# A change to a kernel

A Trainium2 kernel in Tile. Each change is traced through the code before it is run; then its result is given, and at the end why.

## The inputs

The reference program's inputs, by name, type and shape:

~~~text
x: float32 [8, 256, 512]
fside_S2_0: float32 [256]
ctx_2048: float32 [8, 256, 512]
mask_BxSx4224_bf0: bool [8, 256, 1056]
L0_attn_Wq: float32 [512, 512]
L0_attn_Wk: float32 [128, 512]
L0_attn_Wv: float32 [128, 512]
L0_attn_Wo: float32 [512, 512]
L0_attn_lambda_q1: float32 [16]
L0_attn_lambda_k1: float32 [16]
L0_attn_lambda_q2: float32 [16]
L0_attn_lambda_k2: float32 [16]
L0_attn_ln_w: float32 [32]
L0_xattn_k: float32 [32, 512]
L0_ffn_gate_up_proj: float32 [8, 704, 512]
L0_ffn_down_proj: float32 [8, 512, 352]
L0_ffn_router_w: float32 [8, 512]
L1_attn_w_qkv: float32 [1536, 512]
L1_attn_w_o: float32 [512, 512]
L1_xattn_wq: float32 [512, 512]
L1_xattn_wk: float32 [512, 512]
L1_xattn_wv: float32 [512, 512]
L1_xattn_wo: float32 [512, 512]
L1_ffn_W_gate: float32 [16, 512]
L1_ffn_W_qkv: float32 [1536, 512]
~~~

## The kernel

This version passes the check below. Parts that the changes do not touch are left out, as marked.

~~~python
import math
from bisect import insort
from contextlib import ExitStack
import concourse.bass as bass
import concourse.tile as tile
from concourse import mybir
from concourse._compat import with_exitstack
from concourse.masks import make_identity
F32 = mybir.dt.float32
BF16 = mybir.dt.bfloat16
AF = mybir.ActivationFunctionType
ALU = mybir.AluOpType
AX = mybir.AxisListType
PSUM = bass.MemoryType.PSUM
P = 128
B, S, D = 8, 256, 512
NT = B * S // P
TPG = 4
NG = NT // TPG
GT = TPG * P
KB = D // P
# ... lines 22 to 24 left out
LAMBDA_INIT = 0.8 - 0.6 * math.exp(-0.3 * 12)
# ... lines 26 to 28 left out
E, FF = 8, 352
# ... lines 30 to 33 left out
ROWS = B * S + P
# ... lines 35 to 37 left out
VB = 64
SETTLE = KB
EARLY = B - 3
NV = (NT - TPG) * P // VB + H1
@with_exitstack
def decoder_kernel(ctx: ExitStack, tc: tile.TileContext, a: dict, out: bass.AP):
# ... lines 44 to 47 left out
    const = ctx.enter_context(tc.tile_pool(name="const", bufs=1))
    small = ctx.enter_context(tc.tile_pool(name="small", bufs=4))
    def x_tiles(pool):
        return [pool.tile([P, D], F32, tag=f"x{t}", name=f"x{t}") for t in range(NT)]
    rt = ctx.enter_context(tc.tile_pool(name="m_rt", bufs=1))
    x = []
    x_first = ExitStack()
    x.extend(x_tiles(x_first.enter_context(tc.tile_pool(name="xa", bufs=1))))
# ... lines 56 to 69 left out
    dram = ctx.enter_context(tc.tile_pool(name="dram", bufs=1, space=bass.MemoryType.DRAM))
    filters = dram.tile([NH, P, KPAD], F32, tag="filters", name="filters")
    xd = dram.tile([NT, P, D], F32, tag="xd", name="xd")
    xs = dram.tile([E * ROWS, D], F32, tag="xs", name="xs")
# ... lines 74 to 77 left out
    sorted_x = dram.tile([NV * VB, D], F32, tag="sorted_x", name="sorted_x")
# ... lines 79 to 89 left out
    def evacuate(dst, src):
        flip[0] ^= 1
        if flip[0]:
            nc.scalar.copy(dst, src)
        else:
            nc.vector.tensor_copy(dst, src)
    def wait_for(ins, name, reason):
        tc.add_manual_dep(
            ins,
            name,
            mybir.DependencyInfo(mybir.DependencyClass.Sync, mybir.DependencyReason.DATA),
            reason=reason,
        )
    def load_w(slot, at, src, cols, behind=None):
        view = slot[:, at : at + KB * cols].rearrange("p (k c) -> p k c", k=KB)
        ins = nc.sync.dma_start(out=view, in_=src.rearrange("(k p) c -> p k c", p=P))
        if behind:
            wait_for(ins.ins, behind, "not among the tokens' transfers")
# ... lines 108 to 112 left out
    def moments(mv, src, behind=None):
        st = small.tile([P, 6], F32, tag="bn_st", name="bn_st")
        ins = nc.vector.bn_stats(out=st, in_=src)
        if behind:
            wait_for(ins.ins, behind, "not in front of what TensorE waits for")
# ... lines 118 to 133 left out
    def project(ps, lhsT, rhs, n=KB):
        for k in range(n):
            nc.tensor.matmul(ps, lhsT=lhsT(k), rhs=rhs(k), start=(k == 0), stop=(k == n - 1))
    def columns_by_block(ps, dst, w, n, rhs):
# ... lines 138 to 145 left out
        nc.scalar.copy(dst, ps)
    def sum_of_blocks(dst, pt, parts):
        for i in range(pt.shape[1]):
            nc.tensor.transpose(pt[:, i, :], parts[:, i * P : (i + 1) * P], ident)
# ... lines 150 to 153 left out
    MM, TR = 0.86, 0.45
    def by_columns(ps, lhsT, rhs, start, stop):
        for s in range(4):
            cs = slice(32 * s, 32 * s + 32)
            nc.tensor.matmul(ps[cs], lhsT=lhsT[:, cs], rhs=rhs, start=start, stop=stop)
    def product_steps(tile, lhsT, rhs, done, cost=MM, wide=False):
        ps = []
        def step(k):
# ... lines 162 to 169 left out
            if k == KB - 1:
                done(ps[0])
        return [(cost, lambda k=k: step(k)) for k in range(KB)]
    def turned(pools, dst, src, tag="mm"):
        pt = pools.tile([P, KB, P], F32, tag=tag, name="pt")
        for k in range(KB):
            nc.tensor.transpose(pt[:, k, :], src[:, k * P : (k + 1) * P], ident)
        nc.scalar.copy(dst, pt)
    class Batches(list):
        def __getitem__(self, at):
# ... lines 180 to 190 stand in the diff
    def turned_group(work, pools, g, bufs=1):
        xT = []
        def step(ti):
            if ti == 0:
                xT.append(work.tile([P, KB, GT], F32, tag="xT", name="xT", bufs=bufs))
            turned(pools, xT[0][:, :, ti * P : (ti + 1) * P], x[g * TPG + ti])
        return xT, [(0, [(TR, lambda ti=ti: step(ti))]) for ti in range(TPG)]
# ... lines 198 to 201 left out
    class Pipeline:
        def __init__(self):
            self.steps = []
        def push(self, *stages):
            self.steps.append(list(stages))
            for step in reversed(self.steps):
                step.pop(0)()
            self.steps = [step for step in self.steps if step]
        def flush(self):
            while self.steps:
                for step in reversed(self.steps):
                    step.pop(0)()
                self.steps = [step for step in self.steps if step]
    def diff_attention(xh, ch):
        st0 = ctx.enter_context(ExitStack())
        wpool = st0.enter_context(tc.tile_pool(name="w_diff", bufs=1))
# ... lines 218 to 266 left out
        nc.scalar.activation(lam[:, 0:2], lam[:, 0:2], AF.Exp)
# ... lines 268 to 271 left out
        def prepare(work, pools, g, at, here):
# ... lines 273 to 275 left out
            xT, turns = turned_group(work, pools, g)
            batches = [slice(b * S, (b + 1) * S) for b in range(2)]
            def values(ti, ps=[]):
                if ti == 0:
                    ps.append(pools.tile([P, TPG, P], F32, tag="mm", name="ps_v"))
                for k in range(KB):
                    by_columns(
                        ps[-1][:, ti, :],
                        xT[0][:, k, ti * P : (ti + 1) * P],
# ... lines 285 to 288 left out
                if ti == TPG - 1:
                    nc.scalar.copy(v, ps.pop())
            values_steps = [(MM, lambda ti=ti: values(ti)) for ti in range(TPG)]
            def keys(tokens):
                def done(ps):
# ... lines 294 to 296 left out
                return product_steps(
                    lambda: pools.tile([P, n], F32, tag="mm", name="ps_k"),
                    lambda k: wk[:, k, :],
                    lambda k: xT[0][:, k, tokens],
                    done,
                    MM * n / GT,
                )
            if g:
                need = turns + [(0, values_steps), (0, keys(slice(0, GT)))]
            else:
                need = turns[:2] + [(0, keys(batches[0]))]
                need += [(3, steps) for _, steps in turns[2:]]
                need += [(8, keys(batches[1])), (9, values_steps)]
            for b, tokens in enumerate(batches):
                for c, first in enumerate((0, 1, 4, 5)):
                    block = feature_block(pools, qT, xT, wq, 0, c, HD0**-0.5, tokens)
                    need.append((8 * b + first, block))
            need.sort(key=lambda piece: piece[0])
            if g == NG - 1:
                for i in range(2):
                    load_context(work, i)
                for i in range(NT):
                    slot = 16 * g + 6 + i
                    at(slot - here, "fill", [(TR, lambda i=i: turn_context(work, pools, i))])
                for b in range(EARLY):
                    def turn_first(b=b):
                        turned(pools, xh[:, :, b, :], x[2 * b])
                    at(16 * g + 23 + b - here, "fill", [(TR, turn_first)])
            return (
                need,
                lambda rows, c, at, n: qT[rows, c // 4 * 2 + c % 2, at : at + n],
                lambda rows, c, at, n: kz[rows, c // 2 % 2, at : at + n],
# ... lines 329 to 335 left out
        def turn_context(work, pools, i):
# ... lines 337 to 341 left out
            turned(pools, c, cx.pop(i))
# ... lines 343 to 345 left out
        def gather(work, pools, at, yT, n, c, o, r):
# ... lines 347 to 357 left out
            def sums():
# ... lines 359 to 369 left out
                at(1, "mid", lambda: nc.scalar.copy(wide, rr.unsqueeze(2).broadcast_to([P, 8, 32])))
                at(1, "fill", [(TR / 2, lambda: scale(wide))])
            def scale(wide):
# ... lines 373 to 378 left out
                if k == 1:
                    last.extend(out_tile(work, pools, 2 * n + i, yT, at) for i in range(2))
                    for steps in last:
                        at(0, "fill", steps[: KB - 1])
                elif k == KB - 1:
                    for steps in last:
# ... lines 385 to 387 left out
        last = []
# ... lines 389 to 393 left out
        def finish(work, pools, t0, yT, at):
            cost = 2 * (0.4 + TR + KB * MM)
# ... lines 396 to 429 left out
            def roots(i, rr):
                def widen():
                    wide[i] = work.tile([P, H0, 32], F32, tag="wide", name="wide")
                    nc.scalar.copy(wide[i], rr.unsqueeze(2).broadcast_to([P, H0, 32]))
# ... lines 434 to 439 left out
                at(apart + 1, "fill", [(TR, lambda: scaled(i))])
# ... lines 441 to 456 left out
    def long_conv(router, load_experts, xh, ch, ps_t, meanwhile):
        skip = a["fside_S2_0"]
        with ExitStack() as st:
            work = st.enter_context(
                tc.tile_pool(name="c_work", bufs=2, side="right", reuse_waits="tile")
            )
            psum = st.enter_context(tc.tile_pool(name="c_ps", bufs=6, space=PSUM))
# ... lines 464 to 472 left out
            for h in range(NH):
                i, at = divmod(h * NHEAD, P)
                hs = slice(at, at + NHEAD)
# ... lines 476 to 543 left out
        at = pool.tile([P, m], F32, tag="fm_at", name="fm_at")
# ... lines 545 to 571 left out
    def experts(rt):
# ... lines 573 to 596 left out
        before = rt.tile([P, P], F32, tag="before", name="before")
# ... lines 598 to 622 left out
        def router(work, rows_late):
# ... lines 624 to 646 left out
            def route(ps_t, xv, half):
# ... lines 648 to 668 left out
                part = []
                def logits():
                    pt = ps_t.tile([P, PH // 2, P], F32, tag="tr", name="pt_r")
                    i, rows = part.pop()
                    sum_of_blocks(raw[:, i : i + PH // 2, :], pt, rows)
                def token_tile(i, pool):
# ... lines 675 to 690 left out
                    if (i + 1) % (PH // 2) == 0:
                        j = i + 1 - PH // 2
                        rows = pool.tile([P, D], F32, tag="rpart", name="rpart", bufs=1)
# ... lines 694 to 766 left out
        def block_table(ps_t, counts, half, until):
# ... lines 768 to 798 left out
                    nc.vector.tensor_tensor(nb, nb, tables["done"], ALU.subtract)
                return nb
            parts = [blocks_of("nb0", counts)] if half == 0 else [
# ... lines 802 to 804 left out
            if half == 1:
                nc.vector.tensor_tensor(parts[1], parts[1], parts[0], ALU.subtract)
# ... lines 807 to 818 left out
            for i, nb in enumerate(parts):
                last, end = end, t8(f"end{i}")
                if i:
                    nc.vector.tensor_tensor(end[:, 0:1], nb[:, 0:1], last[:, E - 1 :], ALU.add)
# ... lines 823 to 840 left out
            nc.vector.tensor_scalar(ex, ex, float(len(parts) * E - 1), None, ALU.min)
# ... lines 842 to 845 left out
            if half == 0:
                done = tables["done"] = t8("done")
                nc.vector.tensor_scalar(done, first, -1.0, float(NE), ALU.mult, ALU.add)
                nc.vector.tensor_scalar(done, done, 0.0, None, ALU.max)
                nc.vector.tensor_tensor(done, done, parts[0], ALU.min)
            else:
                for i in range(2):
# ... lines 853 to 861 left out
                    of = tables["done"]
                    if i:
                        nc.vector.tensor_tensor(parts[0], parts[0], of, ALU.add)
                        of = parts[0]
                    nc.vector.tensor_tensor(c, c, of.unsqueeze(1).broadcast_to(shape), ALU.mult)
# ... lines 867 to 878 left out
        def blocks(ps_t, buffers, late_tokens, meanwhile, homes, spare):
            with ExitStack() as st:
                late = st.enter_context(tc.tile_pool(name="m_dn", bufs=1, side="right", reuse_waits="tile"))
                work = st.enter_context(tc.tile_pool(name="m_work", bufs=2, side="right", reuse_waits="tile"))
                psum = st.enter_context(tc.tile_pool(name="m_ps", bufs=2, space=PSUM))
                xb, behind, turned_h, silu, adds = {}, [], [], {}, []
                why = "made on the chip by a minimum with the last one"
                def load(b):
# ... lines 887 to 903 left out
                    ins = nc.sync.dma_start(out=to, in_=xs[bass.ds(row, P), :])
                    if half == 0:
                        tc.declare_no_dep(
                            ins.ins,
                            group="dispatch1",
                            reason="all slots of these blocks are of tokens of the first half",
                        )
                        for name in sent:
                            wait_for(ins.ins, name, "the tokens of the first half")
# ... lines 913 to 923 left out
                xT = {}
                def turn(b):
                    xT[b] = work.tile([P, KB, P], F32, tag="xT", name="xT_b")
                    if b < NE:
                        turned(ps_t, xT[b], xb[b][2], "tr")
                    else:
                        transpose(ps_t, xT[b], xb[b][2])
                def gate_up(b, between=lambda: None):
                    e, row, _ = xb.pop(b)
                    x_b = xT.pop(b)
# ... lines 934 to 948 left out
                def turn_hidden():
                    b, e, row, h = behind.pop(0)
# ... lines 951 to 954 left out
                    nc.scalar.copy(hT[:, 0:2, :], pt[:, 0:2, :])
                    (nc.scalar.copy if b < NE else nc.vector.tensor_copy)(
# ... lines 957 to 959 left out
                def down():
                    b, e, row, hT = turned_h.pop(0)
# ... lines 962 to 971 left out
                    if b < NE:
                        nc.scalar.copy(y, po)
# ... lines 974 to 976 left out
                    if b >= NE + NF:
                        tc.declare_no_dep(
                            ins.ins, group="first tiles", reason="no rows of the first tiles in it"
                        )
                    return ins.ins.name
                def first_tile(t, name):
                    x[t] = homes[t]
                    ins = nc.sync.dma_start(out=x[t], in_=xd[t])
                    wait_for(ins.ins, name, "not among the blocks' first transfers")
                    y = (work.tile([P, D], F32, tag="rpart", name="y_1", bufs=1), spare)
                    for j in range(2):
                        ins = gathered(y[j], t, j)
                        tc.add_to_no_dep_group("first tiles", ins.ins)
                    arrived.append(ins.ins.name)
                    def add(name):
                        for j in range(2):
                            ins = weigh(t, j, y[j])
                            wait_for(ins.ins, name, "the rows should be there by then")
                        norm = norm_later(x[t], x[t])
                        def finish(name):
                            wait_for(norm().ins, name, "behind the root on GpSimd")
# ... lines 998 to 1046 left out
                count = nc.values_load(
# ... lines 1048 to 1050 left out
                    skip_runtime_bounds_check_because="a count of blocks",
# ... lines 1052 to 1077 left out
        def combine(t, buffers):
# ... lines 1079 to 1081 left out
            def load():
                ins = nc.sync.dma_start(out=x[t], in_=xd[t])
                if t > TPG + 1:
                    wait_for(ins.ins, arrived[t - 2], "the rows of an earlier tile")
# ... lines 1086 to 1093 left out
        return (before, ones), clear_slots, load_experts, load_gu_last, router, blocks, combine, wide
    def causal_attention(name, prepare, finish, upb=KB, gather=None):
        engines = {
            mybir.EngineType.PE,
            mybir.EngineType.DVE,
            mybir.EngineType.Activation,
            mybir.EngineType.Pool,
# ... lines 1101 to 1107 stand in the diff
            pools = st.enter_context(tc.tile_pool(name=f"{name}_ps", bufs=3, space=PSUM, reuse_waits="tile"))
            start = ExitStack()
            if name == "r":
                start.enter_context(
                    tc.manual_schedule(engines=engines - {mybir.EngineType.Pool})
# ... lines 1113 to 1118 stand in the diff
                n = work.tile([P, 2, 4, 32], BF16, tag=f"terms{i}", name="terms", bufs=1)
                nc.vector.memset(n, 0.0)
                terms.append(n)
            take = work.tile([P, upb], BF16, tag="take", name="take", bufs=1)
            with nc.allow_low_precision("zeros and ones"):
                nc.vector.tensor_reduce(
# ... lines 1125 to 1150 stand in the diff
                    in_=rows,
                    compare_op=ALU.is_ge,
                    fill=-FAR,
                    base=0,
                    pattern=[[0, 8], [-1, P]],
                    channel_multiplier=1,
# ... lines 1157 to 1171 left out
            def turn(n):
# ... lines 1173 to 1178 left out
                            rhs=ident_b,
                            start=True,
                            stop=True,
                        )
                negT[n] = work.tile([P, S], BF16, tag="negT", name="negT")
                nc.scalar.copy(negT[n], ps.rearrange("p i c -> p (i c)"))
# ... lines 1185 to 1196 stand in the diff
                            stop=False,
                        )
# ... lines 1199 to 1215 stand in the diff
                    compare_op=ALU.is_ge,
                    fill=0.0,
                    base=0,
                    pattern=[[0, 8], [1, P]],
                    channel_multiplier=-1,
                )
                if u < units - upb:
                    nc.gpsimd.tensor_tensor(p[:, 3], p[:, 1], p[:, 2], ALU.add)
            def products(u):
                g, b, c = unit(u)
                v = groups[g][2]
                p = pT.pop(u)
# ... lines 1228 to 1279 left out
            def happen(place):
                for f in events.pop((now[0], place), []):
                    f()
            def fill(budget):
                while budget > 0.3:
                    if not current:
                        if after and after[0][0] <= now[0]:
                            due[0] = units + 99
                            current.extend(after.pop(0)[1])
                        elif queue:
                            due[0], steps = queue.pop(0)
# ... lines 1291 to 1293 left out
                    c, f = current.pop(0)
# ... lines 1295 to 1301 left out
            def need(slot):
                spent = 0.0
                while (current and due[0] <= slot) or (queue and queue[0][0] <= slot):
                    while current:
                        c, f = current.pop(0)
                        f()
                        spent += c
                    if queue and queue[0][0] <= slot:
                        due[0], steps = queue.pop(0)
# ... lines 1311 to 1319 left out
            def sums(u):
# ... lines 1321 to 1323 left out
                def rest():
                    nonlocal per_batch
                    divided()
                    if (u - lag) % upb == upb - 1:
                        n = (u - lag) // upb
                        per_batch = finish(work, pools, 2 * n, yT.pop(n), at)
                return rest
            begin(0)
            need(0)
# ... lines 1333 to 1337 left out
            for u in range(units + lag + 2):
# ... lines 1339 to 1341 left out
                if u < units:
# ... lines 1343 to 1360 left out
                    left = fill(left + rate - short - MM) - need(u + 1)
# ... lines 1362 to 1367 left out
                else:
# ... lines 1369 to 1372 left out
                    left = fill(left + rate) - need(u + 1)
# ... lines 1374 to 1382 left out
    def feature_block(pools, r, xT, w, at, c, scale=1.0, tokens=slice(0, GT)):
        cs = slice(at + c * P, at + (c + 1) * P)
        n = tokens.stop - tokens.start
        return product_steps(
            lambda: pools.tile([P, n], F32, tag="mm", name="ps_f"),
            lambda k: w[:, k, cs],
            lambda k: xT[0][:, k, tokens],
# ... lines 1390 to 1392 left out
    def token_block(pools, xT, w, at, ti, done, wide=False):
        return product_steps(
            lambda: pools.tile([P, D], F32, tag="mm", name="ps_t"),
            lambda k: xT[0][:, k, ti * P : (ti + 1) * P],
            lambda k: w[:, k, at : at + D],
            done,
            wide=wide,
        )
    def out_block(pools, yT, i, w, done):
        return product_steps(
# ... lines 1403 to 1405 left out
            done,
# ... lines 1407 to 1409 left out
    def self_attention(w, wqkv, homes, arrive):
# ... lines 1411 to 1416 left out
        def prepare(work, pools, g, at, here):
# ... lines 1418 to 1420 left out
            xT, turns = turned_batches(work, pools, g)
# ... lines 1422 to 1426 left out
            def value(ti, slot):
                return slot, token_block(
                    pools, xT, wqkv, 2 * D, ti, lambda ps: nc.scalar.copy(v[:, ti, :], ps)
                )
            hold = {(1, 0): 5, (1, 1): 6}
            need = []
            for b in range(2):
                tokens = slice(b * S, (b + 1) * S)
                pieces = [(b * KB - (2 if g else 1), steps) for _, steps in turns[2 * b : 2 * b + 2]]
                for c in range(KB):
                    slot = b * KB + c
                    pieces.append(
                        (slot, feature_block(pools, qT, xT, wqkv, 0, c, HD1**-0.5, tokens))
                    )
                    pieces.append((slot, feature_block(pools, kT, xT, wqkv, D, c, 1.0, tokens)))
# ... lines 1442 to 1448 left out
                else:
                    need += pieces
            need.sort(key=lambda piece: piece[0])
# ... lines 1452 to 1456 left out
            return (
                need,
                lambda rows, c, at, n: qT[rows, c, at : at + n],
                lambda rows, c, at, n: kT[rows, c, at : at + n],
                lambda k, h: v[:, k, 32 * h : 32 * h + 32],
            )
        def finish(work, pools, t0, yT, at):
            for i in range(2):
                done = lambda ps, t=t0 + i: add_norm_later(work, t, ps, at)
                at(1, "fill", out_block(pools, yT, i, wo[0], done))
# ... lines 1467 to 1475 left out
    def seven_weights(work, w, eng, behind=None, keep=False):
        (a11, a12), (a21, a22) = quadrants(w)
        sums = [work.tile([P, 2, S], F32, tag="ws", name="ws", bufs=13) for _ in range(4 if keep else 3)]
        ins = eng.tensor_tensor(sums[0], a21, a22, ALU.add)
        if behind:
            wait_for(ins.ins, behind, "not beside the first tokens' sums")
# ... lines 1482 to 1487 left out
    def seven_tokens(work, xT):
        (b11, b21), (b12, b22) = quadrants(xT)
# ... lines 1490 to 1493 left out
        ins = nc.vector.tensor_tensor(t[:, 3], b21, t[:, 1], ALU.subtract)
        token_ends.append(ins.ins.name)
        return b11, b21, t[:, 1], t[:, 2], t[:, 3], t[:, 0], b22
    def seven_products(work, pools, weights, tokens, dst, token_major=False):
        def product(n):
            ps = pools.tile([P, 2, S], F32, tag="mm", name="ps_7")
            rows, cols = (tokens, weights) if token_major else (weights, tokens)
            for i in range(2):
                project(
                    ps[:, i, :],
                    lambda k: rows[n][:, k, i * P : (i + 1) * P],
                    lambda k: cols[n][:, k, :],
# ... lines 1506 to 1508 left out
        def part(name):
            return work.tile([P, 2, S], F32, tag=name, name=name, bufs=1)
        u2, u3 = part("u2"), part("u3")
        add = lambda out, ps, other: nc.vector.tensor_tensor(out, ps, other, ALU.add)
        nc.scalar.copy(u2, product(0))
# ... lines 1514 to 1517 left out
        ps = product(5)
# ... lines 1519 to 1521 left out
    def cross_attention(wq, wk, wv, wo):
        scale = D**-0.5
        def batch(work, pools, ps_s, n, qT, kT, v, cx, ctxT, yT):
            q0 = n % 2 * S
            sc, sm = [], []
            def scores():
                for i in range(2):
                    ps = ps_s.tile([P, 2 * S], F32, tag="sc", name="ps_x")
# ... lines 1530 to 1535 left out
                    sc.append(work.tile([P, 2 * S], F32, tag="sc", name="sc_x"))
                    sm.append(small.tile([P, 1], F32, tag="xsm", name="xsm", bufs=8))
                    nc.scalar.activation(sc[i], ps, AF.Exp, bias=mx, scale=scale, accum_out=sm[i])
                    nc.vector.reciprocal(sm[i], sm[i])
            def products():
                pT = work.tile([P, KB, S], F32, tag="pT", name="pT_x", bufs=1)
                for i in range(2):
                    pt = pools.tile([P, KB, P], F32, tag="mm", name="pt")
                    for k in range(KB):
                        nc.tensor.transpose(pt[:, k, :], sc[i][:, k * P : (k + 1) * P], ident)
# ... lines 1546 to 1548 left out
                    else:
                        nc.scalar.copy(dst, pt)
                for f in range(0, KB, 2):
                    po = pools.tile([P, 2, S], F32, tag="pv", name="po_x", bufs=2)
                    for i in range(2):
                        cols = slice((f + i) * P, (f + i + 1) * P)
                        project(
                            po[:, i, :],
                            lambda k: cx[:, k, cols] if k < 2 else v[:, q0 // P + k - 2, cols],
                            lambda k: pT[:, k, :],
                        )
                    nc.scalar.copy(yT[:, f : f + 2, q0 : q0 + S], po)
# ... lines 1561 to 1567 left out
            def out():
                for i in range(2):
                    at = slice(q0 + i * P, q0 + (i + 1) * P)
# ... lines 1571 to 1574 left out
            return scores, products, out, residual, norms
        with ExitStack() as st:
            work = st.enter_context(tc.tile_pool(name="x_work", bufs=2, reuse_waits="tile"))
            pools = st.enter_context(tc.tile_pool(name="x_ps", bufs=4, space=PSUM, reuse_waits="tile"))
            ps_s = st.enter_context(tc.tile_pool(name="x_pss", bufs=2, space=PSUM, reuse_waits="tile"))
            before = behind = None
            for g in range(NG):
# ... lines 1582 to 1588 left out
                xT = work.tile([P, KB, GT], F32, tag="xT", name="xT", bufs=1)
                for ti in range(TPG):
                    transpose(pools, xT[:, :, ti * P : (ti + 1) * P], x[g * TPG + ti], "mm")
                if g == 0:
                    wq7 = seven_weights(work, wq, nc.vector)
                x7 = seven_tokens(work, xT)
# ... lines 1595 to 1610 left out
                if behind:
                    o = work.tile([P, TPG, D], F32, tag="xT", name="o_x", bufs=1)
# ... lines 1613 to 1632 left out
    def routed_weights(w):
# ... lines 1634 to 1636 left out
        for k in range(KB):
            rows = a["L1_ffn_W_qkv"][k * P : (k + 1) * P, D:]
            for c in range(2):
                nc.sync.dma_start(
                    out=by_head.rearrange("(e p) (k c d) -> k c p e d", p=P, k=KB, c=2)[k, c],
                    in_=rows[:, c * D : (c + 1) * D].rearrange("p (e d) -> p e d", d=HD1),
                )
        return load_w(w, 0, a["L1_ffn_W_qkv"], 3 * D), w[:, g:]
    def routed_attention(wqkv, wg):
# ... lines 1646 to 1649 left out
        def token_turns(work, pools, g):
            xT, turns = turned_group(work, pools, g, bufs=NG)
            turned.append(xT)
            return turns
        def gate_steps(work, pools):
# ... lines 1655 to 1657 left out
            parts = {}
            gated.update(ind=ind, top=top)
            def product(g):
                parts[g] = work.tile([P, GT], F32, tag="gpart", name="gpart", bufs=2)
                columns_by_block(
                    pools.tile([P, GT], F32, tag="mm", name="ps_g"),
                    parts[g],
# ... lines 1665 to 1668 left out
            def total(g):
                pt = pools.tile([P, TPG, P], F32, tag="mm", name="pt_g")
                sum_of_blocks(gate[:, g * TPG : (g + 1) * TPG, :], pt, parts[g])
# ... lines 1672 to 1676 left out
            ], [(TR, lambda g=g: total(g)) for g in range(NG)]
        def sending(work, pools, at):
# ... lines 1679 to 1700 left out
            def place():
# ... lines 1702 to 1718 left out
                c = work.tile(many, F32, tag="gpart", name="c_n", bufs=2)
# ... lines 1720 to 1757 left out
            def send(i):
                ins = nc.gpsimd.indirect_dma_start(
                    out=sorted_x[:, :],
                    out_offset=bass.IndirectOffsetOnAxis(ap=slot[:, i : i + 1], axis=0),
                    in_=x[tiles[i]],
                    in_offset=None,
                )
                tc.declare_no_dep(ins.ins, group="own", reason="every token has its own slot")
                tc.add_to_no_dep_group("own", ins.ins)
                gone.append(ins.ins.name)
            return [(TR / 4, add_up)], [(TR, place)]
# ... lines 1769 to 1775 stand in the diff
                    w_of[j // 4] = nc.values_load_multi_w_load_instructions(
                        gated["which"][0:1, 2 * j : 2 * j + 8],
                        engines=(mybir.EngineType.SP,),
                        min_val=0,
                        max_val=(H1 - 1) * P,
                        skip_runtime_bounds_check_because=why,
                    )[1]
                if j % 8 < 4:
                    wb = work.tile([P, 2, KB, 2 * HD1], F32, tag="wb", name="wb", bufs=4)
                else:
                    wb = wqkv[:, j % 4, D : 2 * D].rearrange("p (i k c) -> p i k c", i=2, k=KB)
                for i in range(2):
                    e = w_of[j // 4][2 * (j % 4) + i]
                    nc.sync.dma_start(
# ... lines 1790 to 1805 stand in the diff
                for k in range(KB):
                    nc.tensor.transpose(pt[:, k, :], rows[j][0][:, k * P : (k + 1) * P], ident)
                nc.scalar.copy(cols[j], pt)
            ps = []
            def product(j):
                if j % 4 == 0:
                    ps.append(pools.tile([P, 4, 2 * HD1], F32, tag="mm", name="ps_kv"))
                xT, (_, wb) = cols.pop(j), rows.pop(j)
                for k in range(KB):
                    for s in range(4):
                        cs = slice(32 * s, 32 * s + 32)
                        nc.tensor.matmul(
                            ps[0][cs, j % 4, :],
                            lhsT=xT[:, k, cs],
                            rhs=wb[:, s // 2, k, :],
# ... lines 1821 to 1823 left out
                if j % 4 == 3:
                    kv = work.tile([P, 4, 2 * HD1], F32, tag="fm", name="kv_j")
                    nc.scalar.copy(kv, ps.pop())
# ... lines 1827 to 1837 left out
            return load, [(TR * 2, lambda j=j: step(j)) for j in range(n + 2)]
        def prepare(work, pools, g, at, here):
# ... lines 1840 to 1856 left out
            def keys_turned():
# ... lines 1858 to 1862 left out
                nc.scalar.copy(kT, pt.rearrange("p t q -> p (t q)"))
            def query(c):
                return feature_block(pools, qT, turned[g], wqkv, 0, c, HD1**-0.5)
            need = []
            if g == 0:
                turns = [token_turns(work, pools, i) for i in range(NG)]
                parts, totals = gate_steps(work, pools)
                adds, places = sending(work, pools, at)
                early = []
                for i in range(NG):
                    early += [step for _, steps in turns[i] for step in steps]
                    if i:
                        early += parts[i - 1]
                    if i > 1:
                        early.append(totals[i - 2])
                q0 = query(0)
                early += q0[:2] + parts[NG - 1] + q0[2:3] + totals[NG - 2 :] + q0[3:]
                early += query(1) + query(2) + adds
                rest = query(3)
                keys = [
                    token_block(pools, turned[0], wqkv, D, ti, lambda ps, ti=ti: key(ti, ps), True)
                    for ti in range(TPG)
                ]
                load, steps = own_values(work, pools)
                n = len(steps)
# ... lines 1888 to 1895 stand in the diff
                        gated["itop"] = itop
                        nc.vector.tensor_tensor(
                            itop,
                            gated["ind"][:, :TPG, :],
                            gated["top"][:, :TPG].unsqueeze(2).broadcast_to([P, TPG, H1]),
                            ALU.mult,
                        )
                    chosen(v[:, ti, :], ps, gated["itop"][:, ti, :])
                values = []
                for ti in range(TPG):
# ... lines 1906 to 1912 stand in the diff
                for j in range(0, len(mixed), 4):
                    need.append((2 + 4 * j // len(mixed), mixed[j : j + 4]))
            else:
                kv = work.tile([P, TPG, 2 * HD1], F32, tag="own", name="own")
                first = 5 if g == 1 else 8 * g - 4
                def fetch(ti):
# ... lines 1919 to 1927 left out
                def spread():
# ... lines 1929 to 1938 left out
                    at(0, "fill", [(TR, keys_turned)])
# ... lines 1940 to 1946 left out
                for c in range(KB):
                    need.append((c, query(c)))
            return (
                need,
                lambda rows, c, at, n: qT[rows, c, at : at + n],
                lambda rows, c, at, n: kT[rows, at : at + n],
                lambda k, h: v[:, k, :],
            )
        def finish(work, pools, t0, yT, at):
# ... lines 1956 to 1962 left out
            for i in range(2):
                at(1, "fill", [(TR, lambda i=i: out(i))])
            return 2 * TR
# ... lines 1966 to 1969 left out
    pool = st_cross.enter_context(tc.tile_pool(name="w_first", bufs=1, side="right"))
# ... lines 1971 to 1974 left out
    with ExitStack() as st_self:
        pool = st_self.enter_context(
            tc.tile_pool(name="w_self", bufs=1, side="right", reuse_waits="tile")
        )
        w = pool.tile([P, 2 * half], F32, tag="w", name="w_l1a")
        with ExitStack() as st_blocks:
            ps_t = st_blocks.enter_context(tc.tile_pool(name="c_pst", bufs=2, space=PSUM))
            parts = [[in_batches(m, i) for m in (first, w)] for i in range(2)]
            part = half - D // 2
            ends = [first[:, i * part : (i + 1) * part] for i in range(2)]
            late_tokens = long_conv(
                lambda work: router(work, w[:, half:]),
                load_experts,
                parts[0],
                parts[1],
# ... lines 1990 to 1993 left out
            blocks(
# ... lines 1995 to 1999 left out
                first[:, 2 * part :],
            )
        wide.close()
        homes = x_tiles(ctx.enter_context(tc.tile_pool(name="xb", bufs=1)))
        x[TPG:] = homes[TPG:]
        w_cross = []
        def arrive(t):
            load, add, norm = combine(t, first)
            def last():
# ... lines 2009 to 2011 left out
            return load, add, last
        self_attention(w, *w_self, homes, arrive)
    with tc.tile_pool(name="w_routed", bufs=1) as pool:
# ... lines 2015 to 2065 left out
~~~

## The check

Each version is built for the chip and then run in the instruction-level simulator with its race detector on. The run must end, and the outputs must be finite and agree with the reference within bounds. A version can fail by a data race, a semaphore race, a deadlock, NaN or inf, wrong values, a read of memory that it has not written, or a refusal by the build. The simulator fills memory that was never written with NaN and refuses most reads of bytes that still belong to an earlier tile. Tile gives a tile its slot at its first write; tiles of one tag take their slots in the order in which the code first writes them, while other ready work may be reordered; a deadlock over slots is found when the kernel is built. The race detector takes semaphore waits and drains, with what follows from them, as order. Queue order serves between TensorE's matmuls and transposes, except in the row-tile case below; on another engine it does not order a compute instruction's write after an earlier compute instruction's read, whatever the distance. It also counts as data races, when nothing orders them, two engines on one PSUM bank and 32-partition quadrant, reads included; two matmuls from different row tiles of one tiling mode into one bank and quadrant; and two Pool instructions in which different Q7 cores both read or both write the same 16 partitions, the cores being counted from each operand's start partition. A wait on an engine's compute instruction covers its earlier compute instructions. Most reads of SBUF or PSUM bytes last written under another tensor's name are refused, padding included.

## Change 1, to the kernel above

~~~diff
--- before.py
+++ after.py
@@ -180,11 +180,16 @@
             rows, k, tokens = at
             b = tokens.start // S
             return list.__getitem__(self, b)[rows, k, tokens.start - b * S : tokens.stop - b * S]
+    placed = []
     def turned_batches(work, pools, g):
         xT = Batches()
         def step(ti):
             if ti % 2 == 0:
-                xT.append(work.tile([P, KB, S], F32, tag="xT", name="xT", bufs=3))
+                xT.append(
+                    placed.pop()
+                    if placed
+                    else work.tile([P, KB, S], F32, tag="xT", name="xT", bufs=3)
+                )
             dst = list.__getitem__(xT, ti // 2)
             turned(pools, dst[:, :, ti % 2 * P : (ti % 2 + 1) * P], x[g * TPG + ti])
         return [xT], [(0, [(TR, lambda ti=ti: step(ti))]) for ti in range(TPG)]
@@ -1101,7 +1106,7 @@
         }
         with ExitStack() as st:
             work = st.enter_context(
-                tc.tile_pool(name=f"{name}_work", bufs=2, **({"reuse_waits": "tile"} if name == "r" else {}))
+                tc.tile_pool(name=f"{name}_work", bufs=2, **({} if name == "a" else {"reuse_waits": "tile"}))
             )
             ps_sc = st.enter_context(tc.tile_pool(name=f"{name}_sc", bufs=1, space=PSUM, reuse_waits="tile"))
             ps_pv = st.enter_context(tc.tile_pool(name=f"{name}_pv", bufs=1, space=PSUM, reuse_waits="tile"))
@@ -1113,6 +1118,8 @@
                 )
             else:
                 st.enter_context(tc.manual_schedule(engines=engines))
+            if name == "s":
+                placed.append(work.tile([P, KB, S], F32, tag="xT", name="xT", bufs=3))
             neg, terms = [], []
             for i in range(2):
                 neg.append(work.tile([P, 3, 4, upb], F32, tag=f"neg{i}", name="neg", bufs=1))
@@ -1125,26 +1132,25 @@
                     take, pick[:, : 3 * upb].rearrange("p (t c) -> p c t", t=3), AX.X, ALU.add
                 )
             groups, negT, pT, yT = {}, {}, {}, {}
-            scores = ps_sc.tile([P, 4, D], F32, tag="sc", name="ps_qk")
-            scores = scores.rearrange("p s (j k) -> p s j k", j=4)
             def unit(u):
                 return u // upb // 2, u // upb % 2, u % upb
             def maxima(u):
                 g, b, c = unit(u)
                 q, k, _ = groups[g]
+                ps = ps_sc.tile([P, 4, D], F32, tag="sc", name="ps_q")
+                block = ps[:, :, : 3 * P].rearrange("p s (j k) -> p s j k", j=3)
                 for j, (i, keys) in enumerate(((0, 0), (1, 1), (1, 0))):
                     for s in range(4):
                         rows = slice(32 * s, 32 * s + 32)
                         nc.tensor.matmul(
-                            scores[:, s, j, :],
+                            block[:, s, j, :],
                             lhsT=q(rows, c, b * S + i * P, P),
                             rhs=k(rows, c, b * S + keys * P, P),
                             start=True,
                             stop=True,
                         )
                 d = work.tile([P, 3, 4, P], F32, tag="rows", name="rows", bufs=1 if name == "s" else 2)
-                for js in (slice(0, 2), slice(2, 3)):
-                    nc.scalar.copy(d[:, js].rearrange("p j s k -> p s j k"), scores[:, :, js])
+                nc.scalar.copy(d.rearrange("p j s k -> p s j k"), block)
                 rows = d[:, 0:2].rearrange("p j s k -> p (j s) k")
                 nc.gpsimd.affine_select(
                     out=rows,
@@ -1185,12 +1191,14 @@
             def weights(u):
                 g, b, c = unit(u)
                 q, k, _ = groups[g]
+                ps = ps_sc.tile([P, 4, D], F32, tag="sc", name="ps_k")
+                block = ps[:, :, : 3 * P].rearrange("p s (j q) -> p s j q", j=3)
                 for j in range(2):
-                    at = 1 if j else slice(0, 4, 3)
+                    at = 1 if j else slice(0, 3, 2)
                     for s in range(4):
                         rows = slice(32 * s, 32 * s + 32)
                         nc.tensor.matmul(
-                            scores[:, s, at, :],
+                            block[:, s, at, :],
                             lhsT=k(rows, c, b * S + j * P, P),
                             rhs=q(rows, c, b * S + j * P, P * (2 - j)),
                             start=True,
@@ -1199,17 +1207,14 @@
                     for s in range(4):
                         rows = slice(32 * s, 32 * s + 32)
                         nc.tensor.matmul(
-                            scores[:, s, at, :],
+                            block[:, s, at, :],
                             lhsT=take[rows, c : c + 1].broadcast_to([32, P]),
                             rhs=negT[u // upb][rows, j * P :],
                             start=False,
                             stop=True,
                         )
                 p = pT[u] = work.tile([P, 4, 4, P], F32, tag="pT", name="pT")
-                for js, at in ((slice(0, 2), slice(0, 2)), (slice(2, 3), slice(3, 4))):
-                    nc.scalar.activation(
-                        p[:, js].rearrange("p j s q -> p s j q"), scores[:, :, at], AF.Exp
-                    )
+                nc.scalar.activation(p[:, 0:3].rearrange("p j s q -> p s j q"), block, AF.Exp)
                 nc.gpsimd.affine_select(
                     out=p[:, 0:2].rearrange("p j s q -> p (j s) q"),
                     in_=p[:, 0:2].rearrange("p j s q -> p (j s) q"),
@@ -1769,7 +1774,7 @@
         gone = []
         def own_values(work, pools):
             n = NV // 2
-            rows, cols, w_of, two_of = {}, {}, {}, []
+            rows, cols, w_of = {}, {}, {}
             why = "made on the chip by a minimum with the last one"
             def load(j):
                 if j % 4 == 0:
@@ -1790,16 +1795,14 @@
                         out=wb[:, i].rearrange("p k c -> p (k c)"),
                         in_=by_head[bass.ds(e, P), :],
                     )
-                if j % 2 == 0:
-                    two = work.tile([P, 2, D], F32, tag="xs", name="xs_j")
-                    ins = nc.sync.dma_start(
-                        out=two,
-                        in_=sorted_x[j * P : (j + 2) * P, :].rearrange("(j p) d -> p j d", p=P),
-                    )
-                    for name in gone:
-                        wait_for(ins.ins, name, "all rows of a head")
-                    two_of.append(two)
-                rows[j] = two_of[-1][:, j % 2], wb
+                if j % 6 < 4:
+                    x_j = work.tile([P, D], F32, tag="xs", name="xs_j", bufs=4)
+                else:
+                    x_j = work.tile([P, D], F32, tag="gpart", name="xs_j", bufs=2)
+                ins = nc.sync.dma_start(out=x_j, in_=sorted_x[j * P : (j + 1) * P, :])
+                for name in gone:
+                    wait_for(ins.ins, name, "all rows of a head")
+                rows[j] = x_j, wb
             def turn(j):
                 cols[j] = work.tile([P, KB, P], F32, tag="xsT", name="xsT", bufs=3)
                 pt = pools.tile([P, KB, P], F32, tag="mm", name="pt")
@@ -1888,8 +1891,6 @@
                 loads = [(0.0, lambda j=j: load(j)) for j in range(n - 2)]
                 early += rest[:2] + places + rest[2:] + loads[:4]
                 early += keys[0] + keys[1] + keys[2] + keys[3] + loads[4:12]
-                early.append((TR, keys_turned))
-                need.append((0, early))
                 def value(ti, ps):
                     if ti == 0:
                         itop = work.tile([P, TPG, H1], F32, tag="itop", name="itop", bufs=1)
@@ -1906,7 +1907,10 @@
                     values += token_block(
                         pools, turned[0], wqkv, 2 * D, ti, lambda ps, ti=ti: value(ti, ps)
                     )
-                mixed = values[: 2 * KB]
+                early += values[:KB]
+                early.append((TR, keys_turned))
+                need.append((0, early))
+                mixed = values[KB : 2 * KB]
                 for j, pair in enumerate(steps):
                     mixed.append(pair)
                     mixed += values[2 * KB + j : 2 * KB + j + 1]
~~~

### Trace

1. Hunks in order.
 - `turned_batches`: the first `xT` comes from a list `placed`, later ones from `work.tile`, tag `xT`, bufs 3.
 - `causal_attention` pool: `reuse_waits="tile"` for every name but `"a"`, so `"s"` gains it.
 - For `"s"` one `xT` tile is made before `neg`.
 - The single `scores` PSUM tile becomes one `[P, 4, D]` tile of tag `sc` in each `maxima` and each `weights`. The used columns per bank are 0:384; the copy and the exp become one instruction each.
 - `own_values`: pair tiles `[P, 2, D]` become `[P, D]` tiles, tag `xs` with bufs 4 or tag `gpart` with bufs 2.
 - The first `values` block (KB = 4 steps) moves in front of `keys_turned`.

2. `placed`: is the tile written before it is read, and is it popped once? `placed` is defined beside `turned_batches`, which precedes any call of `causal_attention`, so the closure resolves. At g=0, ti=0 `placed.pop()` returns the tile, and `turned(...)` writes tokens 0:128, then ti=1 writes 128:256. At ti=2 the list is empty and a fresh tile is made. For g=1 all are fresh. The shape and tag are those of the old call, so the sequence of first writes on tag `xT` is the same: placed, second, third, and then slots rotate. A slot is given at first write, so the early `tile()` call reserves nothing in time. Only the tag's place in the pool moves; the total is the same.

3. `reuse_waits="tile"` on `"s"`: can it drop an order that is needed? By its name it narrows waits on reused memory to the tiles concerned. The builder's treatment of it is not printed; `x_work` and the `"r"` pool carry the same argument. Nothing printed shows an access in `"s"` to memory outside its tiles that relied on the wider wait. This stays a small open risk.

4. `maxima` banks. `ps` is 4 × 512 fp32, four banks; bank s holds columns j*128 for j=0..2. For j=0, s=0..3 the row tile `rows` = 32s..32s+31 writes bank s; the same row tile returns to the same bank for j=1 and 2. Two row tiles never meet in a bank. Each matmul has `start=True` and no accumulation follows, so clearing the bank's bits costs nothing. The copy reads `block`, all 4 × 3 × 128 written elements, to `d` with strides s=128, j=512, k=1: a partition and three free dims, 1536 elements. Columns 384:512 are neither written nor read. The PSUM limit for ScalarE of 4K free elements holds.

5. `weights` indices. For j=0, `at = slice(0, 3, 2)` names columns blocks 0 and 2, 256 columns; `rhs` has `P * (2 - 0)` = 256. Query block 0 goes to 0, query block 1 to 2. For j=1, `at = 1`, 128 columns, `rhs` 128 wide. The matmul with `take` has as `rhs` `negT[...][rows, j * P :]`: 256 then 128 columns, matching. Formerly block 3 held what is now 2, and was copied to `p[:, 2:3]`; now `p[:, 0:3]` takes blocks 0, 1, 2 directly. The values land in the same places, and `p[:, 1] + p[:, 2]` keeps its meaning.

6. Could a `start=True` at j=1 break an open sum? The Trainium skill's PSUM page says `first_mm` clears the whole 2 KiB bank's bits, not the data. In bank s the order is j=0 start, j=0 `take` matmul (`stop=True`), j=1 start, j=1 `take` matmul. By the j=1 start the j=0 sum is final. The j=1 `take` matmul finds its own columns' bits set by its own start. No sum is lost.

7. One slot for `sc`, two makers: does any cycle or bank conflict appear? Space: `sc` 4 banks, `mm` 3, plus `pv`; the same four banks as before. A `maxima` tile has its readers (one copy) in the same call; a `weights` tile has its exp in the same call. The next tile's first matmul therefore waits only on ScalarE work issued earlier, on whole-tile release, which also keeps TensorE off banks ScalarE is reading. Neither reader depends on a later matmul: the copy needs a `rows` slot and the exp a `pT` slot, whose users belong to earlier units. Whether omitted lines still name `scores` cannot be seen; no printed line does.

8. `own_values` slots. NV = 12 * 128 / 64 + H1 = 24 + H1. `(p e d)`-style views with 32-wide heads give H1 = 16, so NV = 40 and n = 20, and `sorted_x` has 2560 rows = 20 * 128; the last load reads 2432:2560, in bounds. By hand: loads 0-3 take the four `xs` slots, 4 and 5 `gpart`, 6-9 `xs` after 0-3, 10 and 11 `gpart` after 4 and 5, 16 and 17 after 10 and 11, 18 and 19 after 12 and 13. Load j therefore needs `turn(j - 6)`.

9. Does that make a cycle, given that loads 4..11 come before every `turn` in `early`? Load 6 needs turn 0, which needs load 0; load 11 needs turn 5, which needs load 5, all earlier on SP. Formerly an even load j needed both turns of the pair two back, up to `turn(j - 3)`; the new demand is looser. `wb` is unchanged: load 8 needs product 0.

10. `gpart` shared. `parts[0..3]` rotate the two slots; `c_n` follows in `place`. Load 4 and load 5 then wait for the third part's successors, namely `parts[3]` and `c_n`. `parts[3]` is read by `totals[NG-2:]`, in `early` ahead of `places`; `c_n` belongs to `place`, also ahead of loads 4..11. Neither printed use waits on loads 4 or later. The later uses of `c_n` are left out. The tile is `[P, D]`, 2 KiB, like `[P, GT]`, so the space is 8 KiB for `xs` as before.

11. Who writes the bytes `turn` reads? Each `x_j` is filled whole by its DMA, and each of these carries `wait_for` on every name in `gone`, as the pair did. `rows[j][0][:, k * P : ...]` on a `[P, D]` tile has the needed shape. `turn` is the only reader; `product` discards it.

12. Moved `values[:KB]`. These are token tile 0's four steps: a `mm` tile at k=0, `value(0, ps)` at k=3. It reads `gated["ind"]`, `gated["top"]`, set by `gate_steps`, and makes `itop` before `chosen`. `turned[0]` and `wqkv` columns 2D:3D exist; loads 4..7 overwrite only D:2D. The key tiles are finished, so `mm` rotates onward. `keys_turned` still follows all keys.

13. `mixed` shrinks from 4*2+22+8 = 38 to 34 entries. The last chunk is j=32: 2 + 128 // 34 = 5, formerly 2 + 144 // 38 = 5. The last value moves from slot 4 to slot 3. No value is skipped or doubled: 4 early, 4 first, then 8 interleaved. `v` is ready no later than before.

14. Weighing. No printed line yields a certain fault. The riskiest new access is the DMA of load 5 into a `gpart` slot that held `c_n`; it is closed by `early += rest[:2] + places + rest[2:] + loads[:4]`, which puts `place` ahead of loads 4..11. Left open are the omitted lines that may use `gpart` or `scores`, and the finer reuse waits in `"s"`. If it failed, a deadlock over slots would be the likeliest. The forecast is a pass.

Verdict before the run: it passes the check (chance of passing: 77 in 100).

### Result

The version passed the check. It also gave the right result on a Trainium2 chip.

## Why change 1 passed

A near version failed with a data race:

~~~text
PsumBankConflict: PSUM bank conflict (core 0): Activation READ(ps_qk_232) and the earlier PE WRITE(ps_qk_232) both use PSUM bank 0, partitions 0-31, and nothing orders them: the earlier instruction is PE instruction #49 and engine Activation is only synchronized with PE instructions through #48.
Prior Instruction I-294 :  PE Matmult out=[dt.float32@ps_qk_232_set+256:[[2048, 128], [1, 128]]] in=[dt.float32@kz_234_set:[[1024, 32], [1, 128]], dt.float32@qT_233_set+128:[[2048, 32], [1, 128]]] start_tensor_calc=True stop_tensor_calc=True tile_size=(32, 128) tile_position=(0, 0) 
[cut]
~~~

From that version to this one (the hunks that bear on the fault; 9 others are left out):

~~~diff
--- before.py
+++ after.py
@@ -1126,25 +1133,4 @@
                 )
             groups, negT, pT, yT = {}, {}, {}, {}
-            scores = ps_sc.tile([P, 4, D], F32, tag="sc", name="ps_qk")
-            scores = scores.rearrange("p s (j k) -> p s j k", j=4)
-            pair, last, near = slice(0, 2), slice(2, 3), slice(3, 4)
-            read = {}
-            def writes(ins, *parts):
-                tc.declare_no_dep(
-                    ins.ins, group=f"{name} off", reason="other columns of the same banks"
-                )
-                for part in parts:
-                    if part in read:
-                        wait_for(ins.ins, read[part], "these columns are read")
-                return ins
-            def reads(ins, part, written):
-                if part == "pair":
-                    tc.declare_no_dep(
-                        ins.ins, group=f"{name} last", reason="other columns of the same banks"
-                    )
-                else:
-                    tc.add_to_no_dep_group(f"{name} off", ins.ins)
-                wait_for(ins.ins, written.ins.name, "these columns are written")
-                read[part] = ins.ins.name
             def unit(u):
                 return u // upb // 2, u // upb % 2, u % upb
@@ -1152,10 +1138,11 @@
                 g, b, c = unit(u)
                 q, k, _ = groups[g]
-                done = []
+                ps = ps_sc.tile([P, 4, D], F32, tag="sc", name="ps_q")
+                block = ps[:, :, : 3 * P].rearrange("p s (j k) -> p s j k", j=3)
                 for j, (i, keys) in enumerate(((0, 0), (1, 1), (1, 0))):
                     for s in range(4):
                         rows = slice(32 * s, 32 * s + 32)
-                        ins = nc.tensor.matmul(
-                            scores[:, s, j, :],
+                        nc.tensor.matmul(
+                            block[:, s, j, :],
                             lhsT=q(rows, c, b * S + i * P, P),
                             rhs=k(rows, c, b * S + keys * P, P),
@@ -1163,14 +1150,6 @@
                             stop=True,
                         )
-                        writes(ins, *([] if s else ["pair"] if j == 0 else ["last"] if j == 2 else []))
-                        if j == 2:
-                            tc.add_to_no_dep_group(f"{name} last", ins.ins)
-                    done.append(ins)
                 d = work.tile([P, 3, 4, P], F32, tag="rows", name="rows", bufs=1 if name == "s" else 2)
-                for part, js, ins in (("pair", pair, done[1]), ("last", last, done[2])):
-                    copy = nc.scalar.copy(
-                        d[:, js].rearrange("p j s k -> p s j k"), scores[:, :, js]
-                    )
-                    reads(copy, part, ins)
+                nc.scalar.copy(d.rearrange("p j s k -> p s j k"), block)
                 rows = d[:, 0:2].rearrange("p j s k -> p (j s) k")
                 nc.gpsimd.affine_select(
@@ -1234,11 +1214,6 @@
                             stop=True,
                         )
-                        writes(ins)
                 p = pT[u] = work.tile([P, 4, 4, P], F32, tag="pT", name="pT")
-                for part, js, cols in (("pair", pair, pair), ("near", last, near)):
-                    exp = nc.scalar.activation(
-                        p[:, js].rearrange("p j s q -> p s j q"), scores[:, :, cols], AF.Exp
-                    )
-                    reads(exp, part, ins)
+                nc.scalar.activation(p[:, 0:3].rearrange("p j s q -> p s j q"), block, AF.Exp)
                 nc.gpsimd.affine_select(
                     out=p[:, 0:2].rearrange("p j s q -> p (j s) q"),
~~~

The easiest place to break was the PSUM tile of tag `sc`, where row tile s writes bank s three times and ScalarE then reads all four banks. In this version one read, `nc.scalar.copy(d.rearrange("p j s k -> p s j k"), block)`, covers every column that the twelve matmuls of `maxima` write. Tile therefore makes it wait for the last of them. The next `ps_q` or `ps_k` has the only slot to wait for, so TensorE stays off those banks until the read is done. `weights` has the same form, with a single exp over `block`.

The near version copied the pair after `done[1]` and declared away the rest: `reason="other columns of the same banks"`. Its message shows the result. PE instruction #49 writes `ps_qk_232_set+256` on 128 partitions from tile position (0, 0), and the conflict is named at bank 0, partitions 0-31. That offset is column block j=2, s=0. Activation is synchronized only through #48, which fits `done[1]`, j=1 and s=3. The read is likely the pair copy, since the message does not print it.

The deciding rule is that bank and quadrant collide, whatever the columns. The message applies it, and the Trainium skill's PSUM page states it. The kernel before the change also read by parts, but had no `declare_no_dep` there, so Tile's bank dependencies protected it.

The trace in hindsight. The forecast was right. Step 7 decided it: one reader per `sc` tile, and TensorE kept off the banks being read. It treats the next tile's writes; that the copy also waits for its own tile's last matmuls, the near version's fault, is left unsaid. Step 14 ranked another access as riskiest.

Recounted: 1536 elements in step 4; 38 and 34 entries, last chunk in slot 5 both times, last value from slot 4 to slot 3 in step 13.

Step 8 took H1 = 16 from 32-wide heads, as its line is left out; steps 7 and 10 left unseen uses of `scores` and `gpart` open, and step 3 the meaning of `reuse_waits`. The pass settles these for the check, and the chip's result was right too.

To carry over. When a change splits or merges ScalarE reads of PSUM, or declares dependencies away because columns differ, check that each read still waits for every matmul into the same bank and quadrant, and that later matmuls wait for the read.
